# Combine phase: the last wide chunk is handled as two single-tile halves, and the late shared-expert work is spread differently over the chunks

A Trainium2 kernel in raw Bass, reviewed for correctness before it was run.

## The reference

~~~python
import numpy as np
import jax
import jax.numpy as jnp
def _softmax(x, axis=-1):
    return jax.nn.softmax(x, axis=axis)
def _gelu(x):
    return jax.nn.gelu(x, approximate=True)
def _silu(x):
    return jax.nn.silu(x)
def _sigmoid(x):
    return jax.nn.sigmoid(x)
def _layernorm(x, axis=-1, eps=1e-05):
    m = jnp.mean(x, axis=axis, keepdims=True)
    v = jnp.var(x, axis=axis, keepdims=True)
    return (x - m) / jnp.sqrt(v + eps)
def _scatter_add(tgt, idx, src, axis=0):
    return tgt.at[idx].add(src)
def _segment_sum(src, seg, n):
    return jax.ops.segment_sum(src, seg, n)
kernel_name = 'mk_adaln_d1_jaxref_r4_48d38d'
def setup_inputs(seed: int=0):
    np.random.seed(seed)
    _w = jnp.asarray
    def _L0_attn_setup():
        import jax, jax.numpy as jnp
        import numpy as np
        B, S, D_IN = (4, 512, 256)
        EMBED, HEADS = (256, 16)
        HEAD_DIM = EMBED // HEADS
        key = jax.random.key(seed)
        k1, k2, k3 = jax.random.split(key, 3)
        x = jax.random.normal(k1, (B, S, D_IN), dtype=jnp.float32)
        lim_qkv = float(np.sqrt(6.0 / (D_IN + 3 * EMBED)))
        lim_o = float(np.sqrt(6.0 / (EMBED + EMBED)))
        w_qkv = jax.random.uniform(k2, (3 * EMBED, D_IN), minval=-lim_qkv, maxval=lim_qkv, dtype=jnp.float32)
        b_qkv = jnp.zeros((3 * EMBED,), dtype=jnp.float32)
        w_o = jax.random.uniform(k3, (EMBED, EMBED), minval=-lim_o, maxval=lim_o, dtype=jnp.float32)
        b_o = jnp.zeros((EMBED,), dtype=jnp.float32)
        return {'x': x, 'w_qkv': w_qkv, 'b_qkv': b_qkv, 'w_o': w_o, 'b_o': b_o}
    _L0_attn_in = _L0_attn_setup()
    def _L0_ffn_setup():
        import jax, jax.numpy as jnp
        import numpy as np
        H = 256
        I = 128
        E = 32
        TOP_K = 6
        N_GROUP = 8
        TOPK_GROUP = 4
        SCALE = 2.5
        N_SHARED = 2
        SI = I * N_SHARED
        B, S = (2, 256)
        key = jax.random.key(seed)
        ks = jax.random.split(key, 8)
        x = jax.random.normal(ks[0], (B, S, H), jnp.float32)
        gate_weight = jax.random.normal(ks[1], (E, H), jnp.float32) * 0.02
        e_score_correction_bias = jax.random.normal(ks[2], (E,), jnp.float32) * 0.01
        experts_gate_up = jax.random.normal(ks[3], (E, 2 * I, H), jnp.float32) * 0.02
        experts_down = jax.random.normal(ks[4], (E, H, I), jnp.float32) * 0.02
        shared_gate_w = jax.random.normal(ks[5], (SI, H), jnp.float32) * 0.02
        shared_up_w = jax.random.normal(ks[6], (SI, H), jnp.float32) * 0.02
        shared_down_w = jax.random.normal(ks[7], (H, SI), jnp.float32) * 0.02
        return {'x': x, 'gate_weight': gate_weight, 'e_score_correction_bias': e_score_correction_bias, 'experts_gate_up': experts_gate_up, 'experts_down': experts_down, 'shared_gate_w': shared_gate_w, 'shared_up_w': shared_up_w, 'shared_down_w': shared_down_w}
    _L0_ffn_in = _L0_ffn_setup()
    _L0_c = _w((lambda *s: np.random.randn(*s).astype(np.float32) * 0.05)(4, 256))
    _L0_wmod = _w((lambda *s: np.random.randn(*s).astype(np.float32) * 0.05)(256, 6 * 256) * 256 ** (-0.5))
    _d = {'L0_attn_x': _L0_attn_in['x'], 'L0_attn_w_qkv': _L0_attn_in['w_qkv'], 'L0_attn_b_qkv': _L0_attn_in['b_qkv'], 'L0_attn_w_o': _L0_attn_in['w_o'], 'L0_attn_b_o': _L0_attn_in['b_o'], 'L0_ffn_gate_weight': _L0_ffn_in['gate_weight'], 'L0_ffn_e_score_correction_bias': _L0_ffn_in['e_score_correction_bias'], 'L0_ffn_experts_gate_up': _L0_ffn_in['experts_gate_up'], 'L0_ffn_experts_down': _L0_ffn_in['experts_down'], 'L0_ffn_shared_gate_w': _L0_ffn_in['shared_gate_w'], 'L0_ffn_shared_up_w': _L0_ffn_in['shared_up_w'], 'L0_ffn_shared_down_w': _L0_ffn_in['shared_down_w'], 'L0_c': _L0_c, 'L0_wmod': _L0_wmod}
    _x0 = _d['L0_attn_x']
    _d['L0_attn_x'] = jax.random.normal(jax.random.fold_in(jax.random.key(seed), 1), (4, 1024, 256), dtype=_x0.dtype)
    del _x0
    return _d
def reference(L0_attn_x, L0_attn_w_qkv, L0_attn_b_qkv, L0_attn_w_o, L0_attn_b_o, L0_ffn_gate_weight, L0_ffn_e_score_correction_bias, L0_ffn_experts_gate_up, L0_ffn_experts_down, L0_ffn_shared_gate_w, L0_ffn_shared_up_w, L0_ffn_shared_down_w, L0_c, L0_wmod):
    def _L0_attn_ref(x, w_qkv, b_qkv, w_o, b_o):
        import jax, jax.numpy as jnp
        import numpy as np
        B, S, D_IN = (4, 512, 256)
        EMBED, HEADS = (256, 16)
        HEAD_DIM = EMBED // HEADS
        b, s, _ = x.shape
        qkv = jnp.einsum('bsi,oi->bso', x, w_qkv) + b_qkv
        qkv = qkv.reshape(b, s, HEADS, 3 * HEAD_DIM).transpose(0, 2, 1, 3)
        q, k, v = jnp.split(qkv, 3, axis=-1)
        scale = 1.0 / jnp.sqrt(jnp.float32(HEAD_DIM))
        attn = jnp.einsum('bhqd,bhkd->bhqk', q, k) * scale
        attn = jax.nn.softmax(attn, axis=-1)
        vals = jnp.einsum('bhqk,bhkd->bhqd', attn, v)
        vals = vals.reshape(b, s, EMBED)
        out = jnp.einsum('bse,oe->bso', vals, w_o) + b_o
        return out
    def _L0_ffn_ref(x, gate_weight, e_score_correction_bias, experts_gate_up, experts_down, shared_gate_w, shared_up_w, shared_down_w):
        import jax, jax.numpy as jnp
        import numpy as np
        H = 256
        I = 128
        E = 32
        TOP_K = 6
        N_GROUP = 8
        TOPK_GROUP = 4
        SCALE = 2.5
        N_SHARED = 2
        SI = I * N_SHARED
        B, S = (2, 256)
        b, s, h = x.shape
        xf = x.reshape(-1, h)
        T = xf.shape[0]
        logits = xf.astype(jnp.float32) @ gate_weight.astype(jnp.float32).T
        scores = jax.nn.sigmoid(logits)
        sfc = scores + e_score_correction_bias[None, :]
        gs = E // N_GROUP
        group_scores = sfc.reshape(T, N_GROUP, gs).max(axis=-1)
        _, gidx = jax.lax.top_k(group_scores, TOPK_GROUP)
        gmask = jnp.zeros((T, N_GROUP), bool).at[jnp.arange(T)[:, None], gidx].set(True)
        smask = jnp.repeat(gmask, gs, axis=1)
        masked = jnp.where(smask, sfc, 0.0)
        _, topk_idx = jax.lax.top_k(masked, TOP_K)
        tw = jnp.take_along_axis(scores, topk_idx, axis=1)
        tw = tw / (tw.sum(-1, keepdims=True) + 1e-20)
        tw = (tw * SCALE).astype(xf.dtype)
        combine = jnp.zeros((T, E), xf.dtype).at[jnp.arange(T)[:, None], topk_idx].add(tw)
        def expert_step(acc, inp):
            gu, dn, c = inp
            g = xf @ gu[:I].T
            u = xf @ gu[I:].T
            o = jax.nn.silu(g) * u @ dn.T
            return (acc + c[:, None] * o, None)
        routed, _ = jax.lax.scan(expert_step, jnp.zeros_like(xf), (experts_gate_up, experts_down, combine.T))
        sh = jax.nn.silu(xf @ shared_gate_w.T) * (xf @ shared_up_w.T)
        shared_out = sh @ shared_down_w.T
        return (routed + shared_out).reshape(b, s, h)
    x = L0_attn_x
    mod = (_silu(L0_c) @ L0_wmod).reshape(L0_c.shape[0], 6, 1, -1)
    sa, ca, ga, sb, cb, gb = (mod[:, 0], mod[:, 1], mod[:, 2], mod[:, 3], mod[:, 4], mod[:, 5])
    ga = (2 * (ga >= 0) - 1) * jnp.maximum(jnp.abs(ga), 0.25)
    gb = (2 * (gb >= 0) - 1) * jnp.maximum(jnp.abs(gb), 0.25)
    h = _layernorm(x, axis=-1) * (1 + ca) + sa
    x = x + ga * _L0_attn_ref(h, L0_attn_w_qkv, L0_attn_b_qkv, L0_attn_w_o, L0_attn_b_o)
    h = _layernorm(x, axis=-1) * (1 + cb) + sb
    x = x + gb * _L0_ffn_ref(h, L0_ffn_gate_weight, L0_ffn_e_score_correction_bias, L0_ffn_experts_gate_up, L0_ffn_experts_down, L0_ffn_shared_gate_w, L0_ffn_shared_up_w, L0_ffn_shared_down_w)
    return x
_drawn_inputs = setup_inputs
def setup_inputs(seed=0):
    import zlib
    import numpy as np
    out = dict(_drawn_inputs(seed))
    spreads = {'L0_attn_b_qkv': (0.0, 0.312), 'L0_attn_b_o': (0.0, 0.314)}
    factors = {'L0_attn_w_qkv': 4.29,
     'L0_ffn_gate_weight': 8.0,
     'L0_ffn_e_score_correction_bias': 8.0,
     'L0_ffn_experts_gate_up': 8.0,
     'L0_ffn_experts_down': 8.0,
     'L0_ffn_shared_gate_w': 8.0,
     'L0_ffn_shared_up_w': 8.0,
     'L0_ffn_shared_down_w': 8.0}
    for name, (base, spread) in spreads.items():
        noise = np.random.default_rng([zlib.crc32(name.encode()), seed]).standard_normal(out[name].shape)
        drawn = base * np.exp(spread * noise) if base else spread * noise
        out[name] = jnp.asarray(drawn.astype(out[name].dtype))
    for name, factor in factors.items():
        out[name] = (out[name] * factor).astype(out[name].dtype)
    return out
~~~

## The kernel before

This version passed the check below.

Parts that the change does not touch are left out, as marked.

~~~python
import itertools
from contextlib import ExitStack
import concourse.bass as bass
from concourse import mybir
from concourse.alu_op_type import AluOpType as ALU
ACT = mybir.ActivationFunctionType
F32 = mybir.dt.float32
BF16 = mybir.dt.bfloat16
I32 = mybir.dt.int32
AX = mybir.AxisListType
P = 128
B, S, D = 4, 1024, 256
H, HD = 16, 16
T = B * S
KC = D // P
CH = 512
TPC = CH // P
CPB = S // CH
LN_EPS = 1e-5
HG = 4
NG = H // HG
KT = S // P
HALF = P // 2
TERMS = 3
QROWS = TERMS * HD
Q_PART = ((0, 0, 1), (0, 1, 2))
K_PART = ((0, 1, 0), (2, 1, 0))
HI, MID, LO = range(3)
E, TOPK = 32, 6
GROUPS, TOPG = 8, 4
EPG = E // GROUPS
INTER = 128
SHARED = 256
ROUTED_SCALE = 2.5
WORD = 4
EBITS = 5
TILES = (T * TOPK - E) // P + E
CAP = T + P
LIST_ROWS = E * CAP + E * P
TARGET = D + E
ROW = D + 2 * E
RES_ROWS = T * TOPK + 2 * E * P
QH = S // 512
STEPS = QH * KT
RING = 3
AHEAD = 3
LAST = B * CPB - 1
WINDOW = 2 * STEPS
DIVIDE = 5
VALUES = 38
PROJECT, TURN, GATE, PLACE = 11, 21, 23, 28
PORTIONS = (0, 11, 15, 19, 24)
KEYS = 8
LOWEST = -3.0e38
STRUCK = -3.2e38
FIRST_GUESS = 0x5F3759DF
ROUNDS = 3
CONSTS = 7 + WORD
VALS_LOADS = 2 * KC
QPART = S
GPART = 4 * QPART + KT * HG * 2 * HD
GU_PART = 10
DOWN_PART = 8
LATE = (3, 4, 5)
SURE = 136
PAIRS = HG // 2
PIECES = HG * (S // P) * 2
HALF_PIECES = PIECES // QH
COLS = HG * KT // QH
# ... lines 70 to 118 left out
LOADS = 2 * 2 * 2 * TERMS + 1
# ... lines 120 to 135 left out
def projection_phase(nc, env):
    NCH = B * CPB
    QKT = 2 * KC
    NARROW = 2 * D
    WIDE = 4 * D
    SHARE = 7
    LAST_CHUNK = NCH - 1
    BESIDE = 4
    with ExitStack() as ctx:
        def sb(name, shape, dt):
            return ctx.enter_context(nc.sbuf_tensor(name, shape, dt))
# ... lines 147 to 168 left out
        psT = ctx.enter_context(nc.psum_tensor("psT", [P, KC, CH], F32))
        psQK = ctx.enter_context(nc.psum_tensor("psQK", [P, QKT, CH], F32))
        psV = ctx.enter_context(nc.psum_tensor("psV", [P, 2, 2, D], F32))
# ... lines 172 to 192 left out
        def _(sp):
# ... lines 194 to 227 left out
            for j in range(QKT):
                sp.wait_ge(qk_stored[j], 16 * NCH)
            for u in range(CPB):
                sp.wait_ge(v_stored[u], 16 * NG * B)
        @block.gpsimd
        def _(pool):
            g = nc.gpsimd
            g.memset(env.ident[:], 0.0).then_inc(zero, 1)
            pool.wait_ge(zero, 1)
            g.affine_select(out=env.ident[:], in_=env.ident[:], compare_op=ALU.not_equal, fill=1.0, base=0,
# ... lines 238 to 252 left out
        def _(dve):
            LN_LINKS = 8
# ... lines 255 to 333 left out
        def _(act):
# ... lines 335 to 369 left out
            act.dma_start(wmod_c[:], wmod[:, :, 0:NARROW]).then_inc(wmod_c_in, 16)
            act.dma_start(wmod_r[:], wmod[:, :, NARROW:NARROW + WIDE]).then_inc(wmod_r_in, 16)
            act.wait_ge(c_in, 16)
            nc.scalar.activation(scT[:], cT[:], ACT.Silu).then_inc(silu, 1)
# ... lines 374 to 457 left out
HOSTED = (PROJECT, PROJECT + 1, TURN, TURN + 1, GATE, PLACE)
class Ring:
    def __init__(self, pieces, total):
        self.bank, self.user_before = {}, {}
        users = []
# ... lines 463 to 469 left out
        for step in range(STEPS * B * NG):
# ... lines 471 to 475 left out
            if c and w in HOSTED:
                take((c - 1, w))
def project_half(pe, env, c, half, to):
    if half == 0:
        pe.wait_ge(env.vals_ok, c + 1)
# ... lines 481 to 521 left out
def route_part(dve, env, chain, c, d, of):
# ... lines 523 to 544 left out
    elif d in (48, 52):
        half = (d - 48) // 4
        dve.wait_ge(env.projected, 2 * c + half + 1)
        dve.wait_ge(env.biased, c + 1)
        pair = slice(half * TPC // 2, (half + 1) * TPC // 2)
# ... lines 550 to 656 left out
    elif d == 117:
        ready()
        dve.wait_ge(env.scattered[c % CPB], 16 * TPC * TOPK * (c // CPB))
        v.scalar_tensor_tensor(out=env.rows_of(c)[:, :, D:TARGET], in0=env.chosen[:], scalar=ROUTED_SCALE,
                               in1=bc(env.wrec[:].unsqueeze(2), TPC, E), op0=ALU.mult, op1=ALU.mult)
# ... lines 662 to 679 left out
    elif d == 120 and c == LAST:
        ready()
        v.tensor_scalar(env.slot6_of(c), env.top[:, :, 0:TOPK], -1.0, None, ALU.add).then_inc(env.routed, 1)
        then(v.tensor_scalar(env.tok6[:], env.tok6[:], float(TOPK * CH), None, ALU.add))
def attention_phase(nc, env, block):
    NGR = B * NG
    ALL = STEPS * NGR
    with ExitStack() as ctx:
        def sb(name, shape, dt):
            return ctx.enter_context(nc.sbuf_tensor(name, shape, dt))
# ... lines 690 to 698 left out
        psE = ctx.enter_context(nc.psum_tensor("psE", [P, 2, 2, 512], F32))
        psM = ctx.enter_context(nc.psum_tensor("psM", [P, RING, 512], F32))
        psO = ctx.enter_context(nc.psum_tensor("psO", [P, 512], F32))
# ... lines 702 to 825 left out
        def _(pool):
# ... lines 827 to 830 left out
            g.iota(env.pad_row[:, TARGET:ROW].bitcast(I32), [[P, E]], base=T * TOPK, channel_multiplier=1
                   ).then_inc(pads_built, 1)
            g.iota(spare_to[:], [[P, E], [0, E]], base=T * TOPK + E * P, channel_multiplier=1).then_inc(pads_built, 1)
            g.memset(env.ones[:], 1.0).then_inc(env.consts, 1)
            g.iota(env.following[:, 0], [[CAP, E]], base=1, channel_multiplier=0, **floats).then_inc(env.consts, 1)
            g.iota(env.list_at[:], [[CAP, E]], base=1, channel_multiplier=0, **floats).then_inc(env.consts, 1)
            g.iota(env.pad_at[:], [[0, 1]], base=-1, channel_multiplier=1, **floats).then_inc(env.consts, 1)
            g.iota(env.tok6[:], [[TOPK * P - TOPK, TPC]], base=-1, channel_multiplier=TOPK, **floats).then_inc(env.consts, 1)
            g.iota(env.tile_no[:], [[P, 2], [1, WORD]], base=1 - WORD, channel_multiplier=1, **floats
                   ).then_inc(env.consts, 1)
# ... lines 841 to 884 left out
            def weights_and_places(c):
# ... lines 886 to 894 left out
                pool.wait_ge(env.slot_ok, c + 1)
                g.tensor_scalar(env.slot6_of(c), env.places[:, :, 0:TOPK], -1.0, None, ALU.add).then_inc(env.slot_read, 1)
                pool.wait_ge(env.slot_read, c + 1)
            def normalise(c):
                b = c // CPB
                wait(pool, env.scattered[c % CPB], 16 * TPC * TOPK * (c // CPB))
                for i in range(TPC):
                    ins = g.tensor_scalar(env.xhat[:, i], env.x2[:, TPC * c + i], env.mean[:, i:i + 1],
# ... lines 903 to 906 left out
                g.tensor_tensor(env.rows_of(c)[:, :, 0:D], env.xhat[:],
                                env.modb[:, b, 1].unsqueeze(1).to_broadcast([P, TPC, D]), ALU.add).then_inc(env.h2_ok, 1)
            def scatter_portion(c, n):
                if c >= 0:
# ... lines 911 to 1018 left out
        def _(pe):
# ... lines 1020 to 1049 left out
            def weighted_values(step):
# ... lines 1051 to 1055 left out
                for h in range(HG):
                    x, pair = divmod(h, PAIRS)
                    mm = nc.tensor.matmul(psO[32 * h:32 * h + 32], va[g][:, kt, 32 * h:32 * h + 32],
                                          probs[:, s % 2, 2 * pair + x], start=(kt == 0), stop=(kt == KT - 1))
                mm.then_inc(summed, 1)
# ... lines 1061 to 1100 left out
def pad(eng, env, e):
    end = eng.value_load(env.pad_slot[0:1, bass.ds(e, 1)], min_val=0, max_val=LIST_ROWS - P)
    eng.dma_start(env.lists[bass.ds(end, P)], env.pad_row[:]).then_inc(env.pads_out, 16)
def scatter_chunk(nc, env, c, first=0, end=TPC * TOPK):
    for n in range(first, end):
        i, j = divmod(n, TOPK)
        nc.gpsimd.indirect_dma_start(
            env.lists[:, :], bass.IndirectOffsetOnAxis(ap=env.slot6_of(c)[:, i, j:j + 1], axis=0),
            env.rows_of(c)[:, i, :], None).then_inc(env.scattered[c % CPB], 16)
def closing_phase(nc, env, block):
    SC = SHARED // P
    BANKS = 3
    ORDER = (LAST - 1, *(c for c in range(LAST - 1) if c not in LATE), LAST)
    END = len(ORDER) - 1
    EARLY_LISTS = 8
    STEPS_ALL = STEPS * B * NG
    with ExitStack() as ctx:
        def sb(name, shape, dt=F32):
            return ctx.enter_context(nc.sbuf_tensor(name, shape, dt))
        def ps(name, shape, dt=F32):
            return ctx.enter_context(nc.psum_tensor(name, shape, dt))
# ... lines 1122 to 1129 left out
        table = sb("table", [P, 2, 2], I32)
        total, need_f, need_cum = (sb(n, [P, E]) for n in ("total", "need_f", "need_cum"))
        need_i = sb("need_i", [P, E], I32)
        act_s = [env.act_s, env.h2T]
# ... lines 1134 to 1144 left out
        env.early_lists = EARLY_LISTS
        env.closing_gu_done, env.late_in = gu_done, env.sem("rt_late_in")
        def turned_of(n):
            c = ORDER[n]
            return env.h2T_of(c) if c >= LAST - 1 else h2Ts[:, (n - 1) % 2]
        def out_of(n):
            return psT[:].rearrange("p k (i d) -> p (k i) d", d=D) if n == END - 1 else psX[:]
        def batch_number(n):
            return sum(ORDER[i] // CPB != ORDER[i - 1] // CPB for i in range(1, n + 1))
# ... lines 1154 to 1170 left out
        def _(act):
# ... lines 1172 to 1194 left out
            act.wait_ge(table_ok, 1)
            for half in range(2):
                act.dma_start(tiles[0:1, half * P:(half + 1) * P], table[:, half]).then_inc(env.table_out, 16)
            gate_shared(END, 1)
            act.wait_ge(gu_done, 2 * SC * len(ORDER))
            act.dma_start(env.h2T_of(LAST), env.h2T_d[LATE[0]]).then_inc(env.late_in, 16)
        @block.vector
        def _(dve):
# ... lines 1203 to 1208 left out
            def scale_shared(k):
                n = first_of_batch(k)
                if k > 1:
                    dve.wait_ge(y_done, first_of_batch(k - 1))
                v.tensor_tensor(env.wsd_g[k % 2][:], env.wsd[:], bc(env.modb[:, ORDER[n] // CPB, 3].unsqueeze(1), KC, D),
                                ALU.mult).then_inc(wsd_ok, 1)
            def multiply_shared(n, m):
# ... lines 1216 to 1219 left out
            def add_shared(n):
                c = ORDER[n]
                dve.wait_ge(y_done, n + 1)
                x2 = env.x2[:, TPC * c:TPC * (c + 1)]
                v.tensor_tensor(x2, out_of(n), x2, ALU.add).then_inc(y_read, 1)
            def part(d, of=None):
                route_part(dve, env, steps, LAST, d, of)
            def normalise():
                dve.wait_ge(env.inverted, 1)
                dve.wait_ge(env.scattered[LAST % CPB], 16 * TPC * TOPK * (LAST // CPB))
                for i in range(TPC):
                    ins = v.tensor_scalar(env.xhat[:, i], env.x2[:, TPC * LAST + i], env.mean[:, i:i + 1],
                                          env.rstd[:, i:i + 1], ALU.subtract, ALU.mult)
                link(ins)
                link(v.tensor_tensor(env.xhat[:], env.xhat[:], bc(env.modb[:, B - 1, 2].unsqueeze(1), TPC, D), ALU.mult))
                v.tensor_tensor(env.last_rows[:, :, 0:D], env.xhat[:], bc(env.modb[:, B - 1, 1].unsqueeze(1), TPC, D),
                                ALU.add).then_inc(env.h2_ok, 1)
            def passed(out, ends):
                return v.tensor_tensor(out, bc(ends[:].unsqueeze(1).unsqueeze(1), 2, WORD, E),
                                       bc(env.tile_no[:].unsqueeze(3), 2, WORD, E), ALU.is_le)
            def sure_tiles():
                dve.wait_ge(env.placed_read, LAST)
                link(v.tensor_tensor(total[:], env.following[:, LAST % 2], env.list_at[:], ALU.subtract))
                link(v.tensor_copy(need_i[:], total[:]))
                link(v.tensor_scalar(need_i[:], need_i[:], P.bit_length() - 1, None, ALU.arith_shift_right))
                link(v.tensor_copy(need_f[:], need_i[:]))
# ... lines 1246 to 1287 left out
            add_shared(2)
            link(v.tensor_tensor(total[:], env.following[:, 0], env.list_at[:], ALU.subtract))
            link(v.tensor_scalar(need_i[:], total[:], float(P - 1), None, ALU.add))
            link(v.tensor_scalar(need_i[:], need_i[:], P.bit_length() - 1, None, ALU.arith_shift_right))
            link(v.tensor_copy(need_f[:], need_i[:]))
            link(v.tensor_tensor(need_f[:], need_f[:], sure[:], ALU.subtract))
            link(v.tensor_tensor_scan(need_cum[:], env.ones_e[:], need_f[:], float(SURE), ALU.mult, ALU.add))
            v.tensor_tensor(total[:], need_cum[:], need_f[:], ALU.subtract)
            link(passed(past_rest, need_cum))
            link(v.tensor_tensor(begun, bc(total[:].unsqueeze(1), 2, E), bc(env.tile_no[:, :, WORD - 1:WORD], 2, E),
                                 ALU.is_le))
            v.tensor_reduce(tile_w[:], past_rest, AX.X, ALU.add)
# ... lines 1300 to 1316 left out
            add_shared(END)
        @block.tensor
        def _(pe):
            t_ = nc.tensor
            def shared_in(n, m, side):
                c = ORDER[n]
# ... lines 1323 to 1327 left out
                if done >= 0:
                    pe.wait_ge(a_ok if kind else silu_ok, done + 1)
                for k in range(KC):
                    mm = t_.matmul(psGU[:, bank(n, m, side)],
# ... lines 1332 to 1334 left out
            def shared_out(n):
                pe.wait_ge(wsd_ok, batch_number(n) + 1)
                pe.wait_ge(a_ok, SC * (n + 1))
                if n == END - 1:
                    pe.wait_ge(env.h2T_ok, KC * (LAST + 1))
                else:
                    wait(pe, y_read, n if n < END else END - 1)
                for i in range(TPC):
                    for m in range(SC):
# ... lines 1344 to 1356 left out
            rest_in(1)
            for half in range(2):
                project_half(pe, env, LAST, half, psT[:, half])
            shared_in(2, 0, 0)
            shared_out(1)
# ... lines 1362 to 1380 left out
def expert_phase(nc, env, block):
    DEEP = 8
    FIRST_PADS = 4
    PAD_ROUNDS = (E - FIRST_PADS) // 2
    BETWEEN = 2
    STEPS = TILES + 3
    with ExitStack() as ctx:
        def sb(name, shape, dt=F32):
            return ctx.enter_context(nc.sbuf_tensor(name, shape, dt))
# ... lines 1390 to 1392 left out
        spare_rows = env.h2Ts[:].rearrange("p n k t -> p (n k t)")[:, 0:(DEEP - TPC) * ROW].rearrange(
            "p (u n) -> p u n", n=ROW)
        rows = [(env.rows if u < TPC else spare_rows)[:, u % TPC] for u in range(DEEP)]
        xT = sb("ex_xT", [P, 2, D])
        silu, act_e, actT = (sb(n, [P, 2, INTER]) for n in ("ex_silu", "ex_act", "ex_actT"))
# ... lines 1398 to 1400 left out
        psX, psGU, psA, psY = (ctx.enter_context(nc.psum_tensor(n, [P, 2, 512], F32)) for n in (
# ... lines 1402 to 1420 left out
        def experts(eng, carried=False):
            words = {}
            over = eng.alloc_register("word_over") if carried else None
            def expert(t, u, back):
                k, n = divmod(u - back + WORD - 1, WORD)
                if isinstance(t, int):
                    key = (t - u) // DEEP, k
                else:
                    key = "round", k
                if key in words:
# ... lines 1431 to 1434 left out
                elif carried and k == 0 and key[0] == "round":
                    words[key] = eng.snap(over, min_val=0, max_val=(1 << EBITS * WORD) - 1)
                else:
                    words[key] = eng.value_load(place[0:1, bass.ds(t - u + WORD * k, 1), 1], min_val=0,
                                                max_val=(1 << EBITS * WORD) - 1)
# ... lines 1440 to 1442 left out
        def _(sp):
# ... lines 1444 to 1447 left out
            for u in range(CPB):
                sp.wait_ge(env.scattered[u], 16 * TPC * TOPK * ((LAST - u + CPB - 1) // CPB))
            def body(t, u):
                if exists(t):
# ... lines 1452 to 1471 left out
            for s in range(TILES // DEEP * DEEP, TILES):
                body(s, s % DEEP)
        @block.tensor
        def _(pe):
            expert = experts(pe, carried=True)
            def body(t, u):
                if u == 0 and exists(t - 1):
                    expert(t, u, 1)
                if exists(t):
                    wait_rows(pe, t, u)
                    wait(pe, x_ok, t - 1)
                    for k in range(KC):
                        mm = nc.tensor.transpose(psX[:, u % 2, k * P:(k + 1) * P], rows[u][:, k * P:(k + 1) * P],
                                                 env.ident[:])
                    mm.then_inc(x_done, 1)
                if exists(t - 1):
# ... lines 1488 to 1493 left out
                    for k in range(KC):
                        mm = nc.tensor.matmul(psGU[:, n, 0:2 * INTER], xT[:, n, k * P:(k + 1) * P],
                                              gu_w[:, bass.ds(e, 1), k].rearrange("p o n -> p (o n)"),
                                              start=(k == 0), stop=(k == KC - 1))
# ... lines 1498 to 1500 left out
                if exists(t - 2):
                    pe.wait_ge(act_ok, t - 1)
                    wait(pe, a_ok, t - 3)
                    nc.tensor.transpose(psA[:, u % 2, 0:P], act_e[:, u % 2], env.ident[:]).then_inc(a_done, 1)
                if exists(t - 3):
                    n = (u + 1) % 2
                    e = expert(t, u, 3)
                    pe.wait_ge(a_ok, t - 2)
                    wait(pe, y_ok, t - 4)
                    nc.tensor.matmul(psY[:, n, 0:D], actT[:, n], down_w[:, bass.ds(e, 1)].rearrange("p o n -> p (o n)"),
                                     start=True, stop=True).then_inc(y_done, 1)
            def wait_rows(eng, t, u):
                eng.wait_ge(rows_in[u], 16 * (t // DEEP + 1) if isinstance(t, int) else (t - u) * (16 // DEEP) + 16)
            pe.wait_ge(env.table_out, 16 * 2)
            pe.wait_ge(env.gu_in, 16 * NG)
# ... lines 1516 to 1531 left out
        def _(dve):
# ... lines 1533 to 1557 left out
            def wait_round(eng, sem, t, u):
                wait(eng, sem, 16 * (t // DEEP) if isinstance(t, int) else (t - u) * (16 // DEEP))
            dve.wait_ge(env.table_out, 16 * 2)
            over_steps(dve, body)
        @block.gpsimd
        def _(pool):
            def send(done, n):
                pool.wait_ge(y_ok, done)
                pool.sem_inc(released, 1)
                nc.gpsimd.indirect_dma_start(
                    env.results[:, :], bass.IndirectOffsetOnAxis(ap=pair[:, n, 1:2], axis=0), y[:, n], None
                    ).then_inc(scattered[n], 16)
            def send_round(i, first):
                for k in range(DEEP):
                    send(DEEP * i + (k + first + 1 - DEEP), (first + k) % DEEP)
            lists = TPC * TOPK - env.early_lists
            first = TILES % DEEP
            unrolled = first + -(-(BETWEEN * lists - first) // DEEP) * DEEP
            for t in range(unrolled):
                send(t + 1, t % DEEP)
                if t % BETWEEN == 0 and t < BETWEEN * lists:
                    scatter_chunk(nc, env, LAST, env.early_lists + t // BETWEEN, env.early_lists + t // BETWEEN + 1)
            rounds = unrolled // DEEP
            mark_at = SURE // DEEP - 2
            with pool.Fori(1 + rounds, 1 + mark_at) as i:
                send_round(i, first)
            for u in range(CPB):
                pool.wait_ge(env.scattered[u], 16 * B * TPC * TOPK)
            pool.wait_ge(env.pads_out, 16 * E)
            nc.gpsimd.memset(mark[:], 0.0).then_inc(marked, 1)
            with pool.Fori(1 + mark_at, TILES // DEEP + 1) as i:
                send_round(i, first)
def combine_phase(nc, env, block):
    WIDE = 2
    NCH = T // P // WIDE
    BUFS = 4
    SUMS = 2
    SC = SHARED // P
    BANKS = 3
    late = [c * CH // P // WIDE + i for c in LATE for i in range(TPC // WIDE)]
    order = [*(c for c in range(NCH) if c not in late), *late]
    with ExitStack() as ctx:
        def sb(name, shape, dt=F32):
            return ctx.enter_context(nc.sbuf_tensor(name, shape, dt))
        most = BUFS * WIDE * TOPK * D
        six = env.wide[:, 0:most].rearrange("p (n i j d) -> p n i j d", n=BUFS, i=WIDE, j=TOPK)
        result = env.wide[:, most:most + BUFS * WIDE * D].rearrange("p (n i d) -> p n i d", n=BUFS, i=WIDE)
        half = TOPK // 2
        def rows_of_pe(n):
            return half - 1 if n < 6 or n >= NCH - 2 else half
        added, halves_done, halves_read, ch = (env.sem("co_" + n) for n in ("added", "halves_done", "halves_read", "chain"))
        psS = ctx.enter_context(nc.psum_tensor("co_psS", [P, SUMS, WIDE, D], F32))
        six_in, stored = ([env.sem(f"co_{n}{u}") for u in range(BUFS)] for n in ("six_in", "stored"))
        (gu_done, silu_ok, a_ok, y_done, y_read, wsd_ok) = (env.sem("late_" + n) for n in (
            "gu_done", "silu_ok", "a_ok", "y_done", "y_read", "wsd_ok"))
        psGU = ctx.enter_context(nc.psum_tensor("late_psGU", [P, BANKS, CH], F32))
        psL = ctx.enter_context(nc.psum_tensor("late_psX", [P, TPC, D], F32))
        act_s = [env.act_s, env.h2T]
        turned_of = [env.h2T_of(LAST), env.h2Ts[:, 0], env.h2Ts[:, 1]]
        batches = sorted({c // CPB for c in LATE})
        wsd_l = [env.wo, sb("late_wsd", [P, KC, D])]
        wsd_of = lambda k: wsd_l[batches.index(LATE[k] // CPB)]
        turned_in = lambda k: ((env.late_in, 16), (env.h2T_in[0], 16 * 3), (env.h2T_in[1], 16 * 2))[k]
        results = env.results[0:T * TOPK].rearrange("(c i p j) d -> c p i j d", i=WIDE, p=P, j=TOPK)
        out = env.out.rearrange("(c i p) d -> c p i d", i=WIDE, p=P)
        def bank(k, m, side):
            return (2 * (SC * k + m) + side) % BANKS
        @block.sync
        def _(sp):
            for u, landed in enumerate(env.landed):
                sp.wait_ge(landed, 16 * ((TILES - u + len(env.landed) - 1) // len(env.landed)))
            for n, c in enumerate(order):
                u = n % BUFS
                wait(sp, added, n - BUFS + 1)
                sp.dma_start(six[:, u], results[c]).then_inc(six_in[u], 16)
        @block.scalar
        def _(act):
            act.wait_ge(env.closing_y_done, env.closing_chunks)
            act.wait_ge(env.x_done, TILES)
            act.wait_ge(env.dest_ok, TILES)
            for n in range(2):
                act.dma_start(env.h2Ts[:, n], env.h2T_d[LATE[n + 1]]).then_inc(env.h2T_in[n], 16)
            def late_silu(k, m):
                act.wait_ge(gu_done, 2 * (SC * k + m) + 1)
                if m == 0:
                    wait(act, y_done, k - 1)
                nc.scalar.activation(act_s[k % 2][:, m], psGU[:, bank(k, m, 0)], ACT.Silu).then_inc(silu_ok, 1)
            for k, m in ((0, 0), (0, 1), (1, 0)):
                late_silu(k, m)
            for n, c in enumerate(order):
                u = n % BUFS
                act.wait_ge(added, n + 1)
                act.dma_start(out[c], result[:, u]).then_inc(stored[u], 16)
                if n in (0, 1, 2):
                    late_silu(*((1, 1), (2, 0), (2, 1))[n])
            for u in range(BUFS):
                act.wait_ge(stored[u], 16 * ((NCH - u + BUFS - 1) // BUFS))
        @block.vector
        def _(dve):
            chain = Chain(dve, ch)
            v = nc.vector
            def scale_late(n):
                v.tensor_tensor(wsd_l[n][:], env.wsd[:], env.modb[:, batches[n], 3].unsqueeze(1).to_broadcast([P, KC, D]),
                                ALU.mult).then_inc(wsd_ok, 1)
            def multiply_late(k, m):
                dve.wait_ge(silu_ok, SC * k + m + 1)
                dve.wait_ge(gu_done, 2 * (SC * k + m) + 2)
                v.tensor_tensor(act_s[k % 2][:, m], psGU[:, bank(k, m, 1)], act_s[k % 2][:, m], ALU.mult).then_inc(a_ok, 1)
            def add_late(k):
                dve.wait_ge(y_done, k + 1)
                x2 = env.x2[:, TPC * LATE[k]:TPC * (LATE[k] + 1)]
                v.tensor_tensor(x2, psL[:], x2, ALU.add).then_inc(y_read, 1)
            def beside(n):
                if n == 1:
                    add_late(0)
                    multiply_late(1, 0)
                elif n == 2:
                    multiply_late(1, 1)
                elif n == 4:
                    add_late(1)
                    multiply_late(2, 0)
                elif n == 5:
                    multiply_late(2, 1)
                elif n == 7:
                    add_late(2)
            dve.wait_ge(env.closing_y_done, env.closing_chunks)
            for n in range(2):
                scale_late(n)
            for m in range(SC):
                multiply_late(0, m)
            for n, c in enumerate(order):
                u, b = n % BUFS, c * WIDE * P // S
                beside(n)
                if c == late[0]:
                    dve.wait_ge(y_read, len(LATE))
                dve.wait_ge(six_in[u], 16 * (n // BUFS + 1))
                for j in (*range(rows_of_pe(n), half), *range(half + 1, TOPK)):
                    chain.link(v.tensor_tensor(six[:, u, :, half], six[:, u, :, half], six[:, u, :, j], ALU.add))
                dve.wait_ge(halves_done, n + 1)
                v.tensor_tensor(six[:, u, :, half], six[:, u, :, half], psS[:, n % SUMS], ALU.add).then_inc(halves_read, 1)
                dve.wait_ge(halves_read, n + 1)
                chain.link(v.tensor_tensor(six[:, u, :, half], six[:, u, :, half],
                                           env.modb[:, b, 3].unsqueeze(1).to_broadcast([P, WIDE, D]), ALU.mult))
                wait(dve, stored[u], 16 * (n // BUFS))
                v.tensor_tensor(result[:, u], six[:, u, :, half], env.x2[:, WIDE * c:WIDE * (c + 1)], ALU.add
                                ).then_inc(added, 1)
        @block.tensor
        def _(pe):
            def late_in(k, m, side):
                if m == 0 and side == 0:
                    pe.wait_ge(*turned_in(k))
                done, kind = divmod(2 * (SC * k + m) + side - BANKS, 2)
                if done >= 0:
                    pe.wait_ge(a_ok if kind else silu_ok, done + 1)
                for j in range(KC):
                    mm = nc.tensor.matmul(psGU[:, bank(k, m, side)],
                                          env.wsg[:, j, side * SHARED + m * P:side * SHARED + (m + 1) * P],
                                          turned_of[k][:, j], start=(j == 0), stop=(j == KC - 1))
                mm.then_inc(gu_done, 1)
            def late_out(k):
                pe.wait_ge(wsd_ok, 2)
                pe.wait_ge(a_ok, SC * (k + 1))
                wait(pe, y_read, k)
                for i in range(TPC):
                    for m in range(SC):
                        mm = nc.tensor.matmul(psL[:, i], act_s[k % 2][:, m, i * P:(i + 1) * P], wsd_of(k)[:, m],
                                              start=(m == 0), stop=(m == SC - 1))
                mm.then_inc(y_done, 1)
            def add_half(n):
                u = n % BUFS
                pe.wait_ge(six_in[u], 16 * (n // BUFS + 1))
                wait(pe, halves_read, n - SUMS + 1)
                for j in range(rows_of_pe(n)):
                    mm = nc.tensor.matmul(psS[:, n % SUMS], env.ident[:], six[:, u, :, j], start=(j == 0),
                                          stop=(j == rows_of_pe(n) - 1))
                mm.then_inc(halves_done, 1)
            pe.wait_ge(env.x_ok, TILES)
            pe.wait_ge(env.act_ok, TILES)
            for m, side in ((0, 0), (0, 1), (1, 0), (1, 1)):
                late_in(0, m, side)
            late_in(1, 0, 0)
            pe.wait_ge(env.a_ok, TILES)
            pe.wait_ge(env.y_ok, TILES)
            add_half(0)
            late_out(0)
            add_half(1)
            late_in(1, 0, 1)
            late_in(1, 1, 0)
            add_half(2)
            late_in(1, 1, 1)
            late_in(2, 0, 0)
            add_half(3)
            late_out(1)
            late_in(2, 0, 1)
            add_half(4)
            late_in(2, 1, 0)
            late_in(2, 1, 1)
            add_half(5)
            late_out(2)
            for n in range(6, NCH):
                add_half(n)
def declare(nc, env, ctx):
    def sb(name, shape, dt):
        return ctx.enter_context(nc.sbuf_tensor(name, shape, dt))
    def dram(name, shape, dt):
        return nc.dram_tensor(name, shape, dt).ap()
    env.sem = lambda name: ctx.enter_context(nc.semaphore(name))
    env.wide = sb("wide", [P, E * KC * 2 * INTER + E * D], F32)
    env.qa, env.qb, env.ka, env.kb = ([env.wide[:, GPART * g + QPART * n:GPART * g + QPART * (n + 1)].bitcast(BF16)
                                       .rearrange("p (h t) -> p h t", h=HG // 2) for g in range(NG)] for n in range(4))
    env.va = [env.wide[:, GPART * g + 4 * QPART:GPART * (g + 1)].rearrange("p (k n) -> p k n", k=KT) for g in range(NG)]
    env.first_max = env.wide[:, GPART * NG + 2 * S:GPART * NG + 2 * S + 2 * COLS].rearrange("p (c k) -> p c k", k=2)
    env.loaded = [env.sem(f"loaded{g}") for g in range(NG)]
    env.key_ones = env.sem("key_ones")
    env.ident = sb("ident", [P, P], F32)
    env.modc = sb("modc", [P, 2, KC, B], F32)
    env.modb = sb("modb", [P, B, 4, D], F32)
    env.mod_d = dram("modulation", (B, 4 * D), F32)
    env.qk_parts = dram("qk_parts", (2, 3, B, KC, P, S), BF16)
    env.v_d = dram("v_values", (B, NG, P, KT, HG * 2 * HD), F32)
    env.max_d = dram("maxima", (HG * KT, P // 32, 32), BF16)
    env.o_d = dram("o_sums", (B, H, HD, HD, S // HD), F32)
    env.inv_d = dram("inverse_sums", (B, H, HD, HD, S // HD), F32)
    env.den_d = dram("sums", (B, NG, HG, HD, S // HD), F32)
    env.h2T_d = dram("turned", (LAST - 1, P, KC, CH), F32)
    env.lists = dram("lists", (LIST_ROWS, ROW), F32)
    env.table_d = dram("tile_table", (2 * P, 2), I32)
    env.results = dram("results", (RES_ROWS, D), F32)
def declare_projection(nc, env, ctx):
    env.wqkv = ctx.enter_context(nc.sbuf_tensor("wqkv", [P, 3, KC, D], F32))
    env.bqk = ctx.enter_context(nc.sbuf_tensor("bqk", [P, 2, KC], F32))
    env.bv_bc = ctx.enter_context(nc.sbuf_tensor("bv_bc", [P, D], F32))
def declare_routing(nc, env, ctx):
    def sb(name, shape, dt=F32):
        return ctx.enter_context(nc.sbuf_tensor(name, shape, dt))
    for_sb = {"wo": [P, KC, D], "wsd": [P, KC, D], "bo_bc": [P, D], "gate_w": [P, KC, E], "ebias": [P, E],
              "wsg": [P, KC, 2 * SHARED], "pad_row": [P, ROW]}
    env.wo, env.wsd, env.bo_bc, env.gate_w, env.ebias, env.wsg, env.pad_row = (
        sb(name, shape) for name, shape in for_sb.items())
    env.nc = nc
    env.x2 = sb("x2", [P, T // P, D])
    env.gu_w = env.wide[:, 0:E * KC * 2 * INTER].rearrange("p (e k n) -> p e k n", e=E, k=KC)
    env.down_w = env.wide[:, E * KC * 2 * INTER:].rearrange("p (e n) -> p e n", e=E)
    env.rows, env.last_rows = (sb(n, [P, TPC, ROW]) for n in ("rows", "last_rows"))
    env.slot6 = sb("slot6", [P, 2, TPC, TOPK], I32)
    env.pad_slot = sb("pad_slot", [P, E], I32)
    env.lists_mark = sb("lists_mark", [P, 2])
# ... lines 1805 to 1820 left out
    env.bent = sb("bent", [P, TPC * E])
    env.masked, env.unmasked = (sb(n, [P, TPC, E + KEYS - TOPK]) for n in ("masked", "unmasked"))
    env.gmax, env.gleft = (sb(n, [P, TPC, GROUPS + KEYS - TOPG]) for n in ("gmax", "gleft"))
    env.gmask, env.top, env.gkeys, env.keys, env.places = (
# ... lines 1825 to 1833 left out
    (env.vals_in, env.vals_ok, env.wo_ok, env.bo_ok, env.x_in, env.biased, env.projected, env.x2_ok, env.stats_ok,
     env.inverted, env.h2_ok, env.turned, env.h2T_ok, env.h2T_out, env.gated, env.bent_ok, env.sc_ok, env.sel_ok,
     env.placed, env.placed_read, env.routed, env.consts, env.zeroed, env.pool_chain, env.dve_chain, env.gu_in,
     env.down_in, env.pads_known, env.pads_out, env.table_out, env.sfc_ok, env.wrec_ok, env.slot_ok, env.slot_read) = (
# ... lines 1838 to 1841 left out
        "table_out", "sfc_ok", "wrec_ok", "slot_ok", "slot_read"))
    env.h2T_of = lambda c: env.h2T[:] if c < LAST else env.xin[:].rearrange("p i d -> p (i d)").rearrange("p (k t) -> p k t", k=KC)
    env.rows_of = lambda c: env.last_rows if c % 2 else env.rows
    env.slot6_of = lambda c: env.slot6[:, c % 2]
def declare_closing(nc, env, ctx):
    env.wsd_g = [env.wo, ctx.enter_context(nc.sbuf_tensor("wsd_g", [P, KC, D], F32))]
# ... lines 1848 to 1860 left out
def layout(given):
    import numpy as np
    D_ = given["L0_attn_x"].shape[-1]
# ... lines 1864 to 1882 left out
def kernel(**inputs):
# ... lines 1884 to 1888 left out
    aps = {name: nc.dram_tensor(f"in_{name}_dram", a.shape, mybir.dt.from_np(a.dtype), kind="ExternalInput").ap()
# ... lines 1890 to 1895 left out
    env.out = nc.dram_tensor("out_0_dram", (T, D), F32, kind="ExternalOutput").ap()
    with ExitStack() as ctx:
        build(nc, env, ctx)
    got = run_bass_kernel_spmd(nc, [{f"in_{name}_dram": a for name, a in arrays.items()}], core_ids=[0])
    return got.results[0]["out_0_dram"].reshape(B, S, D)
~~~

## The change

The combine phase ends on one wide chunk whose load, sums, scaling and store run in series. The change splits that chunk into two 128-token halves, each with its own load, PE partial sum, DVE sums and store, so that one half's store overlaps the other half's arithmetic. It also re-spaces the late shared-expert matmuls, silus, multiplies and adds over the earlier chunks, so that PE, ACT and DVE wait less on each other.

~~~diff
--- before.py
+++ after.py
@@ -1607,8 +1607,11 @@
             return half - 1 if n < 6 or n >= NCH - 2 else half
         added, halves_done, halves_read, ch = (env.sem("co_" + n) for n in ("added", "halves_done", "halves_read", "chain"))
         psS = ctx.enter_context(nc.psum_tensor("co_psS", [P, SUMS, WIDE, D], F32))
         six_in, stored = ([env.sem(f"co_{n}{u}") for u in range(BUFS)] for n in ("six_in", "stored"))
+        FULL = NCH - 1
+        u_last = FULL % BUFS
+        last_in = [(six_in[(FULL + i) % BUFS], 16 * ((FULL + i) // BUFS + 1)) for i in range(WIDE)]
         (gu_done, silu_ok, a_ok, y_done, y_read, wsd_ok) = (env.sem("late_" + n) for n in (
             "gu_done", "silu_ok", "a_ok", "y_done", "y_read", "wsd_ok"))
         psGU = ctx.enter_context(nc.psum_tensor("late_psGU", [P, BANKS, CH], F32))
         psL = ctx.enter_context(nc.psum_tensor("late_psX", [P, TPC, D], F32))
@@ -1625,12 +1628,15 @@
         @block.sync
         def _(sp):
             for u, landed in enumerate(env.landed):
                 sp.wait_ge(landed, 16 * ((TILES - u + len(env.landed) - 1) // len(env.landed)))
-            for n, c in enumerate(order):
+            for n, c in enumerate(order[:FULL]):
                 u = n % BUFS
                 wait(sp, added, n - BUFS + 1)
                 sp.dma_start(six[:, u], results[c]).then_inc(six_in[u], 16)
+            sp.wait_ge(added, FULL - BUFS + 1)
+            for i in range(WIDE):
+                sp.dma_start(six[:, u_last, i], results[order[FULL], :, i]).then_inc(last_in[i][0], 16)
         @block.scalar
         def _(act):
             act.wait_ge(env.closing_y_done, env.closing_chunks)
             act.wait_ge(env.x_done, TILES)
@@ -1643,16 +1649,23 @@
                     wait(act, y_done, k - 1)
                 nc.scalar.activation(act_s[k % 2][:, m], psGU[:, bank(k, m, 0)], ACT.Silu).then_inc(silu_ok, 1)
             for k, m in ((0, 0), (0, 1), (1, 0)):
                 late_silu(k, m)
-            for n, c in enumerate(order):
+            for n, c in enumerate(order[:FULL]):
                 u = n % BUFS
                 act.wait_ge(added, n + 1)
                 act.dma_start(out[c], result[:, u]).then_inc(stored[u], 16)
-                if n in (0, 1, 2):
-                    late_silu(*((1, 1), (2, 0), (2, 1))[n])
+                if n == 0:
+                    late_silu(1, 1)
+                elif n == 2:
+                    late_silu(2, 0)
+                elif n == 5:
+                    late_silu(2, 1)
+            for i in range(WIDE):
+                act.wait_ge(added, FULL + i + 1)
+                act.dma_start(out[order[FULL], :, i], result[:, u_last, i]).then_inc(stored[u_last], 16)
             for u in range(BUFS):
-                act.wait_ge(stored[u], 16 * ((NCH - u + BUFS - 1) // BUFS))
+                act.wait_ge(stored[u], 16 * ((FULL - u + BUFS - 1) // BUFS + (WIDE if u == u_last else 0)))
         @block.vector
         def _(dve):
             chain = Chain(dve, ch)
             v = nc.vector
@@ -1667,26 +1680,28 @@
                 dve.wait_ge(y_done, k + 1)
                 x2 = env.x2[:, TPC * LATE[k]:TPC * (LATE[k] + 1)]
                 v.tensor_tensor(x2, psL[:], x2, ALU.add).then_inc(y_read, 1)
             def beside(n):
-                if n == 1:
-                    add_late(0)
+                if n == 0:
                     multiply_late(1, 0)
                 elif n == 2:
+                    add_late(0)
+                elif n == 3:
                     multiply_late(1, 1)
-                elif n == 4:
+                elif n == 5:
+                    multiply_late(2, 0)
+                elif n == 6:
                     add_late(1)
-                    multiply_late(2, 0)
-                elif n == 5:
+                elif n == 7:
                     multiply_late(2, 1)
-                elif n == 7:
+                elif n == 8:
                     add_late(2)
             dve.wait_ge(env.closing_y_done, env.closing_chunks)
             for n in range(2):
                 scale_late(n)
             for m in range(SC):
                 multiply_late(0, m)
-            for n, c in enumerate(order):
+            for n, c in enumerate(order[:FULL]):
                 u, b = n % BUFS, c * WIDE * P // S
                 beside(n)
                 if c == late[0]:
                     dve.wait_ge(y_read, len(LATE))
@@ -1700,8 +1715,20 @@
                                            env.modb[:, b, 3].unsqueeze(1).to_broadcast([P, WIDE, D]), ALU.mult))
                 wait(dve, stored[u], 16 * (n // BUFS))
                 v.tensor_tensor(result[:, u], six[:, u, :, half], env.x2[:, WIDE * c:WIDE * (c + 1)], ALU.add
                                 ).then_inc(added, 1)
+            c = order[FULL]
+            for i in range(WIDE):
+                total = six[:, u_last, i, half]
+                dve.wait_ge(*last_in[i])
+                for j in (*range(rows_of_pe(FULL), half), *range(half + 1, TOPK)):
+                    chain.link(v.tensor_tensor(total, total, six[:, u_last, i, j], ALU.add))
+                dve.wait_ge(halves_done, FULL + i + 1)
+                chain.link(v.tensor_tensor(total, total, psS[:, (FULL + i) % SUMS, i], ALU.add))
+                chain.link(v.tensor_tensor(total, total, env.modb[:, c * WIDE * P // S, 3], ALU.mult))
+                if i == 0:
+                    dve.wait_ge(stored[u_last], 16 * (FULL // BUFS))
+                v.tensor_tensor(result[:, u_last, i], total, env.x2[:, WIDE * c + i], ALU.add).then_inc(added, 1)
         @block.tensor
         def _(pe):
             def late_in(k, m, side):
                 if m == 0 and side == 0:
@@ -1735,28 +1762,37 @@
             pe.wait_ge(env.act_ok, TILES)
             for m, side in ((0, 0), (0, 1), (1, 0), (1, 1)):
                 late_in(0, m, side)
             late_in(1, 0, 0)
+            late_in(1, 0, 1)
             pe.wait_ge(env.a_ok, TILES)
             pe.wait_ge(env.y_ok, TILES)
             add_half(0)
+            late_in(1, 1, 0)
+            add_half(1)
             late_out(0)
-            add_half(1)
-            late_in(1, 0, 1)
-            late_in(1, 1, 0)
             add_half(2)
             late_in(1, 1, 1)
+            add_half(3)
             late_in(2, 0, 0)
-            add_half(3)
-            late_out(1)
             late_in(2, 0, 1)
             add_half(4)
+            late_out(1)
+            add_half(5)
             late_in(2, 1, 0)
             late_in(2, 1, 1)
-            add_half(5)
+            add_half(6)
+            add_half(7)
             late_out(2)
-            for n in range(6, NCH):
+            for n in range(8, FULL):
                 add_half(n)
+            for i in range(WIDE):
+                pe.wait_ge(halves_read, FULL + i - SUMS + 1)
+                pe.wait_ge(*last_in[i])
+                for j in range(rows_of_pe(FULL)):
+                    mm = nc.tensor.matmul(psS[:, (FULL + i) % SUMS, i], env.ident[:], six[:, u_last, i, j], start=(j == 0),
+                                          stop=(j == rows_of_pe(FULL) - 1))
+                mm.then_inc(halves_done, 1)
 def declare(nc, env, ctx):
     def sb(name, shape, dt):
         return ctx.enter_context(nc.sbuf_tensor(name, shape, dt))
     def dram(name, shape, dt):
~~~

## The check

The check is the build for the chip, then a run in the instruction-level simulator with its race detector on. The run must end, and the outputs must be finite and agree with the reference within bounds. The ways it can end:

A. it passes
B. a data race: two accesses to the same memory (SBUF, PSUM or DRAM) that nothing orders, a PSUM bank conflict among them
C. a semaphore race: a wait that different increments can meet, or an increment or clear that is not ordered with a wait and can change what the wait sees
D. deadlock or hang: instructions wait on each other for ever, whether the build finds the cycle, the simulator stops, or the run times out
E. NaN or inf turns up in an output or on the way
F. wrong values: finite, but they differ from the reference by more than the check allows
G. a read of memory that was never written or still holds another tile's data, or an access out of bounds
H. the build refuses the kernel: no space, an operand or instruction that the hardware rules do not allow, or a check of the builder such as low-precision accumulation
I. the chip stops the program with an error

## The review, before the run

Numbers: `NCH` = 16, `order` = 0..5, 12..15, 6..11, `FULL` = 15, `u_last` = 3. `last_in` = (`six_in[3]`, 64) and (`six_in[0]`, 80).

**Input semaphores of the last chunk (least trusted).** Both half loads go into buffer 3. SP guards them once with `sp.wait_ge(added, FULL - BUFS + 1)`, that is `added` >= 12. Chunk 11, the previous user of buffer 3, is then finished on DVE. It is also finished on PE, since DVE waited for `halves_done` before it incremented `added`. The bytes are free.

Half 0 increments `six_in[3]`. Its earlier loads are chunks 3, 7 and 11, and all were waited for before `added` reached 12. That is ordered.

Half 1 increments `six_in[0]`. Its earlier loads are chunks 0, 4, 8 and 12. Chunk 12's load is issued at `added` >= 9. Its only consumers are the DVE and PE waits for `six_in[0]` >= 64 in chunk 12. Nothing in `added` >= 12 says that either wait has passed or that the load has landed; that needs `added` >= 13.

So chunk 12's load and half 1's load can be in flight together on one semaphore. After chunks 0, 4 and 8 it stands at 48. Sixteen more can come from chunk 12's load, from half 1's load or from a mix, so the waits for 64 can be met by different increments.

Being on one SP queue does not close this. The Trainium skill's page "DMA: Bandwidth & Descriptors" says completion is not FIFO per issuing engine, and warns of exactly two in-flight DMAs sharing a semaphore. The old loop had no such overlap: chunk n was loaded only once chunk n-4, the previous user of the same semaphore, was done. Elsewhere the kernel keeps one semaphore per slot (`rows_in[u]`, `stored[u]`).

**Totals on `six_in`.** 48+16 = 64 and 64+16 = 80 match the tail waits, so there is no hang.

**`halves_done` / `halves_read`.** The loop gives 15 of each. The tail brings `halves_done` to 16 and 17, and DVE waits for 16 and 17. PE waits for `halves_read` >= 14 and 15, both reached by the loop. Safe.

**PSUM `psS`.** One slot is 2*256*4 = 2 KiB, one bank. Half 0 writes slot 1 (last used by chunk 13) and half 1 slot 0 (chunk 14). Each is guarded by the matching `halves_read`, and the two halves never share a bank. Safe.

**`added`, `stored`, `result`.** `added` ends at 17 and ACT waits for 16 and 17. `stored[3]` is 48 before the tail, which DVE waits for, and ends at 80; the last wait is 16*(3+2) = 80. Two stores in flight share it, but only the full total is waited for. Safe.

**Late work, deadlock.** Number the input matmul groups q = 0..11.
- q5 needs `silu_ok` >= 2, available before chunk 0.
- DVE's multiply (1,0) at n=0 needs `gu_done` >= 6, and q5 now precedes the first `add_half`.
- q9 needs `silu_ok` >= 4, given by ACT after `added` >= 1.
- `late_out(1)` needs `a_ok` >= 4, reached at n=3, and `y_read` >= 1, reached at n=2.
- q11 needs `silu_ok` >= 5, given after `added` >= 3.
- `late_out(2)` needs `a_ok` >= 6 at n=7 and `y_read` >= 2 at n=6; `add_half(6)` and `add_half(7)` precede it.

No cycle.

**Late buffers.** `late_silu(2, 0)` still waits for `y_done` >= 1 before it reuses `act_s[0]`. `psL` is held by `y_read`. All three late adds are done before chunk n=10, which waits for `y_read` >= 3. q5 before the `env.y_ok` wait uses the same bank as q2, which was already there. Safe.

**Shapes and values.** `six[:, 3, i]` and `results[11, :, i]` are both [128, 6, 256]. PE sums rows 0 and 1; DVE adds 2, 4 and 5 into row 3. The batch is 11*256//1024 = 2 and the `x2` index is 22+i. All six rows are summed once, in fp32. Dependent tail operations on `total` go through `chain.link`. No unwritten bytes are read.

The open question is whether the detector treats same-queue DMA completions as ordered. The kernel's per-slot semaphores suggest that it does not.

A 0.21, B 0.04, C 0.69, D 0.02, E 0.005, F 0.015, G 0.005, H 0.01, I 0.005
Forecast: C

## The result

The version failed with a semaphore race.

~~~text
SemaphoreRace: SP (I-17418) increments semaphore 242:co_six_in0 from 64 to 80 and is not ordered after PE (I-17851)'s wait for it >= 64, which can be met by SP (I-17411) (incremented it to 64) and also by this update: on hardware the wait may pass after either.
~~~

## The repair

A later version passed the same check. Against the failing version:

~~~diff
--- before.py
+++ after.py
@@ -1604,19 +1604,19 @@
         result = env.wide[:, most:most + BUFS * WIDE * D].rearrange("p (n i d) -> p n i d", n=BUFS, i=WIDE)
         half = TOPK // 2
         def rows_of_pe(n):
             return half - 1 if n < 6 or n >= NCH - 2 else half
         added, halves_done, halves_read, ch = (env.sem("co_" + n) for n in ("added", "halves_done", "halves_read", "chain"))
         psS = ctx.enter_context(nc.psum_tensor("co_psS", [P, SUMS, WIDE, D], F32))
         six_in, stored = ([env.sem(f"co_{n}{u}") for u in range(BUFS)] for n in ("six_in", "stored"))
         FULL = NCH - 1
         u_last = FULL % BUFS
-        last_in = [(six_in[(FULL + i) % BUFS], 16 * ((FULL + i) // BUFS + 1)) for i in range(WIDE)]
+        last_in = [(six_in[u_last], 16 * (FULL // BUFS + 1)), (env.late_in, 2 * 16)]
         (gu_done, silu_ok, a_ok, y_done, y_read, wsd_ok) = (env.sem("late_" + n) for n in (
             "gu_done", "silu_ok", "a_ok", "y_done", "y_read", "wsd_ok"))
         psGU = ctx.enter_context(nc.psum_tensor("late_psGU", [P, BANKS, CH], F32))
         psL = ctx.enter_context(nc.psum_tensor("late_psX", [P, TPC, D], F32))
         act_s = [env.act_s, env.h2T]
         turned_of = [env.h2T_of(LAST), env.h2Ts[:, 0], env.h2Ts[:, 1]]
         batches = sorted({c // CPB for c in LATE})
         wsd_l = [env.wo, sb("late_wsd", [P, KC, D])]
         wsd_of = lambda k: wsd_l[batches.index(LATE[k] // CPB)]
~~~

## Why

**The lines.** The failing version gave the second half of the last chunk a borrowed semaphore:

`last_in = [(six_in[(FULL + i) % BUFS], 16 * ((FULL + i) // BUFS + 1)) for i in range(WIDE)]`

With `NCH` = 16, `FULL` = 15 and `BUFS` = 4, half 0 gets `six_in[3]` with a wait for 64. Half 1 gets `six_in[0]` with a wait for 80. Both halves write buffer 3, so `six_in[0]` no longer follows the buffer it counts for.

**The order of events.** Loads 0, 4, 8 and 12 take `six_in[0]` to 16, 32, 48 and 64. In `add_half(12)`, PE waits `pe.wait_ge(six_in[u], 16 * (n // BUFS + 1))`, which is `six_in[0]` >= 64. DVE has the same wait in its own trip 12.

SP issues load 12 once `added` >= 9. It issues both half loads after `sp.wait_ge(added, FULL - BUFS + 1)`, that is `added` >= 12. That proves chunk 11 finished and buffer 3 is free. It says nothing of chunk 12, whose completion is `added` >= 13.

So half 1's increment may arrive while PE still waits for 64, with load 12 perhaps still in flight.

**Matching the message.** "From 64 to 80" is half 1's load, and the increment to 64 is load 12. SP's stream between them agrees if each wait is one instruction (the body of `wait` is left out). Load 12 is I-17411, then come wait, load 13, wait, load 14, the `added` wait, half 0, and half 1 at I-17418. PE's I-17851 is then the wait of `add_half(12)`, the only PE wait for 64 on that semaphore.

**Why the old loop was clean.** Load n waited for `added` >= n - 3, so chunk n - 4 was done. That chunk was also the previous user of the same semaphore, so PE's and DVE's waits on it had passed.

**The repair.** One line changes:

`last_in = [(six_in[u_last], 16 * (FULL // BUFS + 1)), (env.late_in, 2 * 16)]`

The first entry is the same as before in value: `six_in[3]` and 64. The second entry is the cure. `env.late_in` is incremented by 16 in the closing phase when the turned chunk is loaded. PE waits for that 16 through `turned_in(0)`, in the first matmul group of the combine phase, before `add_half(0)`.

Every later `added` depends on `halves_done`, which PE increments after that wait. By `added` >= 12 the wait for 16 has therefore passed, and half 1 takes the count from 16 to 32. SP, DVE and PE all read the pair from `last_in`, so none needed editing.

This removes the shared count and is not a silencing of the check: load 12 is again the only thing that can bring `six_in[0]` to 64.

**Not involved.** The re-spacing of `late_in`, `late_out`, the silus and `beside`, the two tail banks of `psS`, and the shared `stored[3]` are unchanged in the version that passed.

**Not settled.** The message names PE's wait only. DVE's equal wait in trip 12 has the same exposure by the code, but no report shows it. Keeping `six_in[0]` and delaying half 1 until `added` >= 13 should also order it; that is not run.

## On a chip

It could do harm: if half 1's engine completions fill the count before all of load 12 has landed, PE or DVE would sum stale rows in buffer 0, giving wrong output with no error. This rests on the Trainium skill's page "DMA: Bandwidth & Descriptors", which reports stale partitions on trn2 when two in-flight DMAs share a semaphore. How often the timing here would allow it is not shown, since load 12 is issued about three chunks earlier.

## The review in hindsight

The review named the fault and the letter. The step that decided it was to ask what the single guard proves for each semaphore separately: "Nothing in `added` >= 12 says that either wait has passed or that the load has landed; that needs `added` >= 13." It did not stop at finding buffer 3 free, nor at finding the totals 64 and 80 equal to the waits.

It left 0.21 on passing, because it could not tell whether the checker orders completions of DMAs from one queue. The message settles this: both increments come from SP, and the tool still treats either as able to meet the wait.

The safe findings on `psS`, `stored`, `late_silu` and the late matmul groups agree with the repaired version, which kept those lines and passed.

## What to carry to other kernels

When a load is split or moved to another slot's semaphore, check the guard twice: once for the buffer it overwrites and once for every earlier wait on the semaphore it increments. A guard that frees the buffer need not cover the semaphore's last wait. Two DMAs in flight on one semaphore are not put in order by sharing an issuing queue, and totals that match the waits do not rule out this fault. Before a semaphore is reused, check that every earlier increment of it has landed or that every wait for an earlier count of it, on every engine, is proved past when the new increment is issued; the repair's reuse of `env.late_in` passed the check.
